# A change to a kernel

A Trainium2 kernel in raw Bass for eight cores. Each change is traced through the code before it is run; then its result is given, and at the end why.

## The inputs

From the reference program:

~~~python
kernel_name = 'mk_dlrm_tower_d1_rec_r8_aa4b4a'
~~~

The reference program's inputs, by name, type and shape, before any split over the cores:

~~~text
dense_ctx: float32 [1024, 16]
ids: int32 [1024, 32]
tbl_0: float32 [12500, 32]
tbl_1: float32 [1000, 32]
tbl_2: float32 [125000, 32]
tbl_3: float32 [1250, 32]
tbl_4: float32 [125000, 32]
tbl_5: float32 [1250, 32]
tbl_6: float32 [1000, 32]
tbl_7: float32 [1250, 32]
tbl_8: float32 [1000, 32]
tbl_9: float32 [125000, 32]
tbl_10: float32 [125000, 32]
tbl_11: float32 [125000, 32]
tbl_12: float32 [1000, 32]
tbl_13: float32 [12500, 32]
tbl_14: float32 [1250, 32]
tbl_15: float32 [12500, 32]
tbl_16: float32 [125000, 32]
tbl_17: float32 [12500, 32]
tbl_18: float32 [12500, 32]
tbl_19: float32 [12500, 32]
tbl_20: float32 [12500, 32]
tbl_21: float32 [1000, 32]
tbl_22: float32 [12500, 32]
tbl_23: float32 [1000, 32]
tbl_24: float32 [12500, 32]
tbl_25: float32 [1250, 32]
tbl_26: float32 [12500, 32]
tbl_27: float32 [1000, 32]
tbl_28: float32 [1250, 32]
tbl_29: float32 [1250, 32]
tbl_30: float32 [1250, 32]
tbl_31: float32 [1250, 32]
W_top1: float32 [272, 512]
b_top1: float32 [512]
W_top2: float32 [512, 256]
b_top2: float32 [256]
W_top3: float32 [256, 1]
L0_rec_filter_0: float32 [1, 1024, 128]
L0_rec_filter_1: float32 [1, 4096, 128]
~~~

## The kernel

This version passes the check below. Parts that the changes do not touch are left out, as marked.

~~~python
from contextlib import ExitStack
import numpy as np
import concourse.bass as bass
from concourse import mybir
P = 128
F32 = mybir.dt.float32
F32R = mybir.dt.float32r
I32 = mybir.dt.int32
U32 = mybir.dt.uint32
ALU = mybir.AluOpType
ACT = mybir.ActivationFunctionType
AX = mybir.AxisListType.X
CORES = 8
BATCH = 1024
FIELDS = 32
DIM = 32
UNITS = 128
DENSE = 16
HID1, HID2 = 512, 256
ROWS = BATCH // CORES
GATHER_ROWS = P // FIELDS
GATHERS = ROWS // GATHER_ROWS
SLABS = 8
SLAB_ROWS = ROWS // SLABS
SLAB_GATHERS = SLAB_ROWS // GATHER_ROWS
COLS = SLAB_ROWS * DIM
TILES = COLS // P
TILE_DIM = DIM // TILES
SHIFTS = P // FIELDS
EARLY = 2
FULL = FIELDS // 2 // SHIFTS
LAST = FULL
LAST_FIELDS = FIELDS // 2
CHUNKS = FULL + 1
PAIR_COLS = FULL * P + LAST_FIELDS
BLOCKS = 3
BLOCK_K = BLOCKS * FIELDS
TWO = 2
FOLDS = FULL + TWO
GROUP = 4
TILE_STEPS = FIELDS // GROUP
STEPS = TILES * TILE_STEPS
MIX_BANKS = 6
ROLES = ["ADADADAD", "ADADAADA"] * 2
FIRST_ROLES = ["ADADAADA", "ADADADAD", "ADADADAD", "ADADAADA"]
LAST_ROLES = ["ADADADAD", "ADADADAD", "ADADADDD", "ADADADAD"]
PROD_TILES = 4
MAX_A = max(r.count("A") for r in FIRST_ROLES + ROLES + LAST_ROLES)
GATHER_AT = [1, 3, 5, 7]
PACE = 2
ALL_TILES = SLABS * TILES
LAST_TILE = ALL_TILES - 1
BY_DMA = ALL_TILES - 2
HALF_SLOTS = 2
def roles(tile):
    of_slab = FIRST_ROLES if tile < TILES else ROLES if tile < ALL_TILES - TILES else LAST_ROLES
    return of_slab[tile % TILES]
def a_steps(tile):
    return [k for k, r in enumerate(roles(tile)) if r == "A"]
def d_steps(tile):
    return [k for k, r in enumerate(roles(tile)) if r == "D"]
def prods_before(tile):
    return sum(len(a_steps(i)) for i in range(tile))
def macs_before(tile):
    return sum(len(d_steps(i)) for i in range(tile)) * GROUP
def additions(tile):
    products = len(a_steps(tile))
    return products - HALF_SLOTS - 1 if tile < BY_DMA else products - 1
def sums_before(tile):
    return sum(additions(i) for i in range(tile))
LEAD = {
    "x0": [29],
    "pairs": [60, 54, 48, 42, 36], "last high": [29], "last low": [26],
    "layer 1": [26, 23, 20, 17, 15], "finish": [12], "low": [11], "sum": [-7],
}
EARLY_LEAD = {
    1: LEAD | {"x0": [28], "multiply": [28, 27, 26, 25, 24], "copy": [26, 24, 22, 20, 18],
               "transpose": [24, 22, 20, 18, 16], "layer 1": [14, 13, 12, 11, 10], "finish": [7], "low": [6],
               "sum": [-17], "pairs": [], "last high": [], "last low": []},
    EARLY: LEAD | {"pairs": [42, 39, 36, 33, 29], "last high": [27], "last low": [25],
                   "multiply": [], "copy": [], "transpose": []},
    EARLY + 1: LEAD | {"pairs": [50, 46, 42, 38], "multiply": [], "copy": [], "transpose": []},
}
LATER_LEAD = LEAD | {"multiply": [], "copy": [], "transpose": []}
FIRST_SUM_AT = 9
SUM2_AT, FIRST_SUM2_AT = 26, 10
ADD_AT, ADD_LAG = 3, 3
WARM_UP = 38
MLP_AFTER = 5
HALVES = 2
HALF_COLS = COLS // HALVES
HALF_TILES = TILES // HALVES
HALF_ROWS = SLAB_ROWS // HALVES
HALF_GATHERS = SLAB_GATHERS // HALVES
HALF_DIM = DIM // HALF_TILES
GROUPS = HALVES + SLABS - 1
VECTOR_COPIES = [1, 3]
W1_HIGH = [0, 2, 6]
W1_HIGH_AT = {0: 6, 2: 7}
W1_LOW = [2, 4, 6]
W1_LOW_AT = {1: [6, 7]}
W0_LAST_AT = 3
W0_HIGH_AT, W0_LOW_AT = 8, 17
MLP_EARLY = [2, 1, 1]
W1_PIECES = 4
PIECE_STEPS = TILE_STEPS // W1_PIECES
SMALL = SLAB_ROWS + HALF_ROWS + HID1 // P + HID2 // P + HID2 // P
def offsets_of_tables(rows):
    first = np.cumsum([0] + rows[:-1])
    return np.tile(first, GATHER_ROWS).astype(np.int32)[:, None]
def fold_rows():
    a, b = np.full((2, P, FOLDS), -1)
    for t in range(FOLDS):
        if t < FULL:
            m, s = np.divmod(np.arange(P), SHIFTS)
            other = (m + s + SHIFTS * t) % FIELDS
            used = np.full(P, True)
        else:
            block, m, which = np.unravel_index(np.arange(P), (P // FIELDS, LAST_FIELDS, TWO))
            other = m + LAST_FIELDS
            used = (block < BLOCKS) & (which == t - FULL)
        a[used, t] = (other * FIELDS + m)[used]
# ... lines 123 to 125 left out
def block_ones():
    column = np.arange(P)[:, None]
    return np.concatenate([column // TILE_DIM == np.arange(SLAB_ROWS), column // HALF_DIM == np.arange(HALF_ROWS)],
                          axis=1).astype(np.float32)
def column_rows():
    order = np.arange(ROWS).reshape(SLABS, SLAB_GATHERS, GATHER_ROWS)
    first = order[0].reshape(HALVES, HALF_GATHERS, GATHER_ROWS).transpose(0, 2, 1)
    return np.concatenate([first.reshape(-1), order[1:].transpose(0, 2, 1).reshape(-1)])
def group_of(tile):
    return tile // HALF_TILES if tile < TILES else HALVES - 1 + tile // TILES
def copied_by(n, half, t):
    if n > 0:
        return "scalar", HALVES * (CHUNKS - len(VECTOR_COPIES)) + (n - 1) * CHUNKS + t + 1
    mine = [c for c in range(CHUNKS) if (c in VECTOR_COPIES) == (t in VECTOR_COPIES)]
    return "vector" if t in VECTOR_COPIES else "scalar", half * len(mine) + mine.index(t) + 1
def turned_before(n):
    return 0 if n <= 0 else (HALVES + n - 1) * CHUNKS
def wait(engine, semaphore, count):
    if count > 0:
        engine.wait_ge(semaphore, count)
def due(step, work):
    for n in range(1, SLABS):
        for part, lead in enumerate(EARLY_LEAD.get(n, LATER_LEAD)[work]):
            if n * STEPS - lead == step and (work != "pairs" or part < chunks(n)):
                if not work.startswith("last") or has_last(n):
                    yield n, part
def gathers_before(tile):
    return min((EARLY + 1) * SLAB_GATHERS + PACE * min(tile, TILES) + max(tile - TILES, 0), GATHERS)
def has_last(n):
    return n >= EARLY and (n - EARLY) % TWO == 0
def chunks(n):
    return CHUNKS if has_last(n) else FULL
def pairs_before(n):
    return sum(chunks(m) for m in range(EARLY, n))
def lasts_before(n):
    return sum(has_last(m) for m in range(EARLY, n))
def cur1_before(n):
    return 0 if n <= 0 else HALVES + n - 1
def bank_taken(step):
    tile, k = divmod(step, TILE_STEPS)
    if k in a_steps(tile):
        return "A", prods_before(tile) + a_steps(tile).index(k) + 1
    return "D", macs_before(tile) + (d_steps(tile).index(k) + 1) * GROUP
def build_program(nc, dense_t, ids_t, table, folds_in, tails_in, last_folds_in, w1_in, small_in,
                  top1_in, top1_d_in, top2_in, out):
    ctx = ExitStack()
    with ctx:
        def sb(name, shape, dt=F32):
            return ctx.enter_context(nc.sbuf_tensor(name, shape, dt))
        def ps(name):
            return ctx.enter_context(nc.psum_tensor(name, [P, 512], F32))
        def sem(name):
            return ctx.enter_context(nc.semaphore(name))
# ... lines 179 to 181 left out
        x0 = sb("x0", [P, SLABS - EARLY, TILES, FIELDS])
        x0_twice = sb("x0_twice", [P, EARLY, TILES, 2 * FIELDS])
        turning = sb("turning", [P, TILES, PAIR_COLS])
        ident = sb("ident", [P, P])
# ... lines 186 to 202 left out
        prod = sb("prod", [P, PROD_TILES, MAX_A, GROUP * UNITS])
        w1_raw = prod[:, 2:4, :, :].rearrange("p t a c -> p (t a c)")
        part = sb("part", [P, 2, GROUP * UNITS])
        folded = sb("folded", [P, 2 * UNITS])
        cur2 = sb("cur2", [P, 2, UNITS])
# ... lines 208 to 224 left out
        sums_ps = ps("sums_ps")
        acc2_ps = sums_ps[:, ROWS:ROWS + UNITS]
        scratch = nc.dram_tensor("fields_scratch", (SLABS, 2 * FIELDS, COLS), F32, kind="Internal").ap()
        ids_loaded = sem("ids_loaded")
        idx_ready = sem("idx_ready")
        gathered_half = [sem(f"gathered_half{i}") for i in range(HALVES)]
# ... lines 231 to 259 left out
        prods_done = sem("prods_done")
        macs_done = sem("macs_done")
        slots_added = [sem(f"slots_added{i}") for i in range(2)]
        sums_done = sem("sums_done")
        folds_done = sem("folds_done")
        last_added = sem("last_added")
        last_folded = sem("last_folded")
# ... lines 267 to 278 left out
        STEP_COLS = GROUP * UNITS
        row, slab = COLS, 2 * FIELDS * COLS
        PIECE_COLS = PIECE_STEPS * STEP_COLS
        N_MLP = 4
        def by_tile(ap):
            return ap.rearrange("p (j b d) -> p b j d", b=SLAB_ROWS, d=TILE_DIM)
        def by_row(ap):
            return ap.rearrange("p (b j d) -> p b j d", j=TILES, d=TILE_DIM)
        def mlp_bank(c):
            return mix[(SLABS * STEPS + c) % MIX_BANKS]
        def half_cols(half):
            return slice(half * HALF_COLS, (half + 1) * HALF_COLS)
        def half_by_tile(ap):
            return ap.rearrange("p (j b d) -> p b j d", b=HALF_ROWS, d=HALF_DIM)
        def half_by_row(ap):
            return ap.rearrange("p (b j d) -> p b j d", b=HALF_ROWS, d=HALF_DIM)
        def half_bank(half):
            return (layer1_ps if half == 0 else sums_ps)[:, 0:HALF_COLS]
        def landing(half, t):
            return mix[(half * CHUNKS + t) % MIX_BANKS][:, 0:HALF_COLS]
        def tiles_of(n, half):
            return slice(half * HALF_TILES, (half + 1) * HALF_TILES) if n == 0 else slice(0, TILES)
        def scale_of(n, j, h):
            return x0_twice[:, n, j, h:h + 1] if n < EARLY else x0[:, n - EARLY, j, h:h + 1]
        def x0_pairs(n, half, t):
            tiles = tiles_of(n, half)
            count = tiles.stop - tiles.start
            first = (n * TILES + tiles.start) * 2 * FIELDS
            row_of = [EARLY * TILES * 2 * FIELDS, P]
            by_tiles = [2 * FIELDS, count]
            if t < FULL:
                one = bass.AP(x0_twice, first, [row_of, by_tiles, [1, FIELDS], [0, SHIFTS]])
# ... lines 311 to 318 left out
        def _(sp):
            def read_w1(i):
                cols = slice(i * PIECE_COLS, (i + 1) * PIECE_COLS)
                sp.dma_start(w1_raw[:, cols], w1_in[i, :, :]).then_inc(w1_loaded[i], 16)
            def write_fields(n):
                sp.wait_ge(gathered[n], 16 * SLAB_GATHERS)
                for copy in range(2):
                    rows = scratch[n, copy * FIELDS:(copy + 1) * FIELDS, :]
                    sp.dma_start(rows.rearrange("f (r g d) -> r f g d", r=GATHER_ROWS, d=DIM),
                                 land[:, n * SLAB_GATHERS:(n + 1) * SLAB_GATHERS, :]
                                 ).then_inc(scratch_written[n], 16)
            def fields(n, first, *dims):
                return bass.AP(scratch.tensor, n * slab + first * row, [*dims, [1, COLS]])
            def read_windows(n):
                sp.wait_ge(scratch_written[n], 16 * 2)
                wait(sp, pairs_ready, pairs_before(n - 1))
                sp.dma_start(base[:, n % 2, :],
                             fields(n, 0, [row, FIELDS], [0, SHIFTS])).then_inc(window_loaded[n], 16)
                for t in range(FULL):
                    sp.dma_start(window[:, n % 2, t, :],
                                 fields(n, SHIFTS * t, [row, FIELDS], [row, SHIFTS])).then_inc(window_loaded[n], 16)
            def read_last(n):
                two = [0 if n + 1 == SLABS else slab, TWO]
                if n + 1 < SLABS:
                    sp.wait_ge(scratch_written[n + 1], 16 * 2)
                for to, first in ((base_last, 0), (window_last, LAST_FIELDS)):
                    for block in range(BLOCKS):
                        sp.dma_start(to[block * FIELDS:(block + 1) * FIELDS, n // TWO % 2, :],
                                     fields(n, first, [row, LAST_FIELDS], two)).then_inc(last_loaded[n], 16)
            sp.dma_start(ids_sb[:], ids_t).then_inc(ids_loaded, 16)
            sp.wait_ge(ids_loaded, 16)
            sp.dma_start(folds[:], folds_in).then_inc(fold_loaded, 16)
            sp.dma_start(tails[:], tails_in).then_inc(fold_loaded, 16)
            sp.wait_ge(gathered_half[0], 16 * HALF_GATHERS)
            read_w1(0)
            sp.wait_ge(gathered_half[1], 16 * HALF_GATHERS)
            for i in range(1, W1_PIECES):
                read_w1(i)
            sp.dma_start(last_folds[:], last_folds_in).then_inc(last_fold_loaded, 16)
            sp.dma_start(small[:], small_in).then_inc(small_loaded, 16)
            for n in range(EARLY, SLABS):
                if has_last(n):
                    write_fields(n)
                read_windows(n)
                if has_last(n):
                    if n + 1 < SLABS:
                        write_fields(n + 1)
                    read_last(n)
                if n == MLP_AFTER:
                    sp.dma_start(dense[:], dense_t).then_inc(mlp_loaded, 16)
                    sp.dma_start(top1[:], top1_in).then_inc(mlp_loaded, 16)
                    sp.dma_start(top1_d[:], top1_d_in).then_inc(mlp_loaded, 16)
                    sp.dma_start(top2[:], top2_in).then_inc(mlp_loaded, 16)
            sp.wait_ge(y_ready, 1)
            sp.dma_start(out, y_sb[:]).then_inc(stored, 16)
            sp.wait_ge(stored, 16)
        @block.gpsimd
        def _(pool):
            def gather(g):
                nc.gpsimd.indirect_dma_start(
                    out=land[:, g, :], out_offset=None, in_=table,
                    in_offset=bass.IndirectOffsetOnAxis(ap=idx[:, g:g + 1].bitcast(U32), axis=0),
                ).then_inc(gathered_half[g // HALF_GATHERS] if g < SLAB_GATHERS else gathered[g // SLAB_GATHERS], 16)
            def add_product(tile, i):
                products = len(a_steps(tile))
                mine = [prod[:, tile % PROD_TILES, a, :] for a in range(products)]
                total = part[:, tile % 2, :]
                if i == 0:
                    wait(pool, folds_done, 2 * (tile - 2) + 1)
                else:
                    pool.wait_ge(sums_done, sums_before(tile) + i)
                if i + 2 < products:
                    pool.wait_ge(prods_done, prods_before(tile) + i + 3)
                    nc.gpsimd.tensor_tensor(total, mine[1] if i == 0 else total, mine[i + 2],
                                            ALU.add).then_inc(sums_done, 1)
                else:
                    pool.wait_ge(macs_done, macs_before(tile + 1))
                    nc.gpsimd.tensor_tensor(total, total, mine[0], ALU.add).then_inc(sums_done, 1)
            def fold(tile, i):
                if i == 0:
                    wait(pool, folds_done, 2 * tile)
                    pool.wait_ge(sums_done, sums_before(tile + 1))
                    nc.gpsimd.tensor_tensor(folded[:], part[:, tile % 2, 0:2 * UNITS], part[:, tile % 2, 2 * UNITS:],
                                            ALU.add).then_inc(folds_done, 1)
                else:
                    pool.wait_ge(folds_done, 2 * tile + 1)
                    wait(pool, acc2_added, tile - 1)
                    nc.gpsimd.tensor_tensor(cur2[:, tile % 2, :], folded[:, 0:UNITS], folded[:, UNITS:],
                                            ALU.add).then_inc(folds_done, 1)
            def add_slots(tile):
                slots = prod[:, tile % PROD_TILES, 0:2 * HALF_SLOTS, :].rearrange("p a c -> p (a c)")
                half = HALF_SLOTS * GROUP * UNITS
                pool.wait_ge(prods_done, prods_before(tile) + 2 * HALF_SLOTS)
                pool.wait_ge(macs_done, macs_before(tile + 1))
                nc.gpsimd.dma_start(slots[:, 0:half], slots[:, half:], accum_op=ALU.add
                                    ).then_inc(slots_added[tile % 2], 16)
            def add_rest(tile):
                mine = [prod[:, tile % PROD_TILES, a, :] for a in range(len(a_steps(tile)))]
                total = part[:, tile % 2, :]
                pool.wait_ge(slots_added[tile % 2], 16 * (tile // 2 + 1))
                wait(pool, folds_done, 2 * (tile - 2) + 1)
                nc.gpsimd.tensor_tensor(total, mine[0], mine[1], ALU.add).then_inc(sums_done, 1)
                for i, more in enumerate(mine[2 * HALF_SLOTS:]):
                    pool.wait_ge(prods_done, prods_before(tile) + 2 * HALF_SLOTS + i + 1)
                    pool.wait_ge(sums_done, sums_before(tile) + i + 1)
                    nc.gpsimd.tensor_tensor(total, total, more, ALU.add).then_inc(sums_done, 1)
                for i in range(2):
                    fold(tile, i)
            def add_up_last():
                add_rest(BY_DMA - 1)
                for i in range(additions(BY_DMA)):
                    add_product(BY_DMA, i)
                for i in range(2):
                    fold(BY_DMA, i)
            nc.gpsimd.memset(ident[:], 0.0).then_inc(ident_steps, 1)
            pool.wait_ge(ident_steps, 1)
            nc.gpsimd.affine_select(out=ident[:], in_=ident[:], compare_op=ALU.not_equal, fill=1.0,
                                    base=0, pattern=[[-1, P]], channel_multiplier=1).then_inc(ident_steps, 1)
            pool.wait_ge(ids_loaded, 16)
            nc.gpsimd.tensor_tensor(idx[:], ids_sb[:, 0:GATHERS],
                                    ids_sb[:, GATHERS:GATHERS + 1].to_broadcast([P, GATHERS]),
                                    ALU.add).then_inc(idx_ready, 1)
            pool.wait_ge(idx_ready, 1)
            for g in range(SLAB_GATHERS):
                gather(g)
            pool.wait_ge(fold_loaded, 16 * 2)
            nc.gpsimd.tensor_tensor(w0[:, 0:FULL, :], folds[:, 0, :, :], folds[:, 1, :, :], ALU.add).then_inc(w0_ready, 1)
            pool.wait_ge(multiplied, CHUNKS)
            gather(SLAB_GATHERS)
            pool.wait_ge(multiplied, HALVES * CHUNKS)
            gather(SLAB_GATHERS + 1)
            pool.wait_ge(transposed, HALVES * CHUNKS)
            gather(SLAB_GATHERS + 2)
            pool.wait_ge(layer1_done, HALVES)
            gather(SLAB_GATHERS + 3)
            for i, step in enumerate(GATHER_AT):
                pool.wait_ge(mix_done, step + 1)
                gather(EARLY * SLAB_GATHERS + i)
            for tile in range(BY_DMA):
                add_slots(tile)
                if tile > 0:
# ... lines 460 to 464 left out
        def _(act):
            def round_w1(k):
                cols = slice(k * STEP_COLS, (k + 1) * STEP_COLS)
                act.wait_ge(w1_loaded[k // PIECE_STEPS], 16)
                nc.scalar.activation(w1_hi[:, cols], w1_raw[:, cols], ACT.Copy).then_inc(w1_high, 1)
            def round_w0():
                act.wait_ge(w0_ready, 3)
                nc.scalar.activation(w0_last[:], w0[0:BLOCK_K, FULL:, :], ACT.Copy).then_inc(w0_high, 1)
            def multiply(n, s):
                j, k = divmod(s, TILE_STEPS)
                tile = n * TILES + j
                i = a_steps(tile).index(k)
                if s == a_steps(tile)[0] and n >= EARLY:
                    act.wait_ge(x0_ready, n - EARLY + 1)
                if i == 0:
                    before = tile - PROD_TILES
                    wait(act, sums_done, sums_before(before + 1))
                act.wait_ge(mix_done, n * STEPS + s + 1)
                for u in range(GROUP):
                    cols = slice(u * UNITS, (u + 1) * UNITS)
                    h = k * GROUP + u
                    op = nc.scalar.activation(prod[:, tile % PROD_TILES, i, cols],
                                              mix[(n * STEPS + s) % MIX_BANKS][:, cols],
                                              ACT.Copy, scale=scale_of(n, j, h))
                op.then_inc(prods_done, 1)
            def round_last(n):
                act.wait_ge(pairs_ready, pairs_before(n) + CHUNKS)
                wait(act, layer1_done, cur1_before(n) if n > EARLY else 0)
                nc.scalar.activation(pairs_last[:], pairs[0:BLOCK_K, n % 2, LAST, :], ACT.Copy).then_inc(last_high, 1)
            def copy_pairs(n, half, t):
                act.wait_ge(transposed, turned_before(n) + half * CHUNKS + t + 1)
                k = P if t < FULL else LAST_FIELDS
                cols, came = (half_cols(half), landing(half, t)) if n == 0 else (slice(0, COLS), layer1_ps[:])
                nc.scalar.activation(pairs[0:k, n, t, cols], came[0:k, :], ACT.Copy).then_inc(copied_scalar, 1)
            def finish_first(half):
                came = half_bank(half)
                act.wait_ge(layer1_done, half + 1)
                nc.scalar.activation(cur1_hi[:, 0, half_cols(half)], came, ACT.Relu)
                nc.scalar.activation(half_by_row(cur1[:, half_cols(half)]), half_by_tile(came),
                                     ACT.Relu).then_inc(cur1_ready, 1)
            def finish_layer1(n):
                act.wait_ge(layer1_done, cur1_before(n) + 1)
                wait(act, mix_done, (n - 1) * STEPS)
                nc.scalar.activation(cur1_hi[:, n % 2, :], layer1_ps[:], ACT.Relu)
                act.wait_ge(sum1_ready, n)
                nc.scalar.activation(by_row(cur1[:]), by_tile(layer1_ps[:]), ACT.Relu).then_inc(cur1_ready, 1)
# ... lines 511 to 537 left out
            act.wait_ge(sum2_done, GROUPS)
            nc.scalar.activation(sum2[:], sums_ps[:, 0:ROWS], ACT.Copy).then_inc(sum2_ready, 1)
            act.wait_ge(small_loaded, 16)
            for c in range(0, HID1 // P, 2):
# ... lines 542 to 550 left out
        def _(dve):
            def low_w1(k):
                cols = slice(k * STEP_COLS, (k + 1) * STEP_COLS)
                dve.wait_ge(w1_high, k + 1)
                nc.vector.tensor_tensor(w1_lo[:, cols], w1_raw[:, cols], w1_hi[:, cols].bitcast(F32),
                                        ALU.subtract).then_inc(w1_low, 1)
            def low_w0():
                dve.wait_ge(w0_high, 1)
                low = slice(2 * FIELDS, 3 * FIELDS)
                nc.vector.tensor_tensor(w0_last[low, :, :], w0[low, FULL:, :], w0_last[low, :, :].bitcast(F32),
                                        ALU.subtract).then_inc(w0_low, 1)
            def transpose_twice(n, half):
                if n == 0:
                    dve.wait_ge(gathered_half[half], 16 * HALF_GATHERS)
                else:
                    dve.wait_ge(gathered[n], 16 * SLAB_GATHERS)
                tiles = tiles_of(n, half)
                mine = land[:, n * SLAB_GATHERS + tiles.start:n * SLAB_GATHERS + tiles.stop, :]
                mine = mine.rearrange("p g (j d) -> p j g d", j=tiles.stop - tiles.start)
                for copy in range(2):
                    nc.vector.transpose(x0_twice[:, n, tiles, copy * FIELDS:(copy + 1) * FIELDS],
                                        mine).then_inc(x0_twice_ready, 1)
            def transpose_x0(n):
                if n < EARLY:
                    transpose_twice(n, 0)
                    return
                dve.wait_ge(gathered[n], 16 * SLAB_GATHERS)
                mine = land[:, n * SLAB_GATHERS:(n + 1) * SLAB_GATHERS, :]
                nc.vector.transpose(x0[:, n - EARLY, :, :],
                                    mine.rearrange("p g (j d) -> p j g d", j=TILES)).then_inc(x0_ready, 1)
            def multiply_columns(n, half, t):
                if t == 0:
                    dve.wait_ge(x0_twice_ready, 2 * (half + 1 if n == 0 else cur1_before(n) + 1))
                    wait(dve, transposed, turned_before(n))
                to, one, other = x0_pairs(n, half, t)
                nc.vector.tensor_tensor(to, one, other, ALU.mult).then_inc(multiplied, 1)
            def copy_first_pairs(half, t):
                dve.wait_ge(transposed, half * CHUNKS + t + 1)
                nc.vector.tensor_copy(pairs[:, 0, t, half_cols(half)], landing(half, t)).then_inc(copied_vector, 1)
            def multiply_pairs(n, i):
                if i == 0:
# ... lines 592 to 596 left out
                else:
                    dve.wait_ge(last_loaded[n], 16 * 2 * BLOCKS)
                    two = n // TWO % 2
                    wait(dve, last_low, lasts_before(n))
                    nc.vector.tensor_tensor(by_tile(pairs[0:BLOCK_K, n % 2, LAST, :]), by_row(window_last[:, two, :]),
                                            by_row(base_last[:, two, :]), ALU.mult).then_inc(pairs_ready, 1)
            def split_last(n):
                dve.wait_ge(last_high, lasts_before(n) + 1)
                low = slice(FIELDS, 2 * FIELDS)
                nc.vector.tensor_tensor(pairs_last[low, :], pairs[low, n % 2, LAST, :],
                                        pairs_last[low, :].bitcast(F32), ALU.subtract).then_inc(last_low, 1)
            def split_first(half):
                cols = half_cols(half)
                dve.wait_ge(cur1_ready, half + 1)
                nc.vector.scalar_tensor_tensor(cur1_lo[:, 0, cols], half_bank(half), 0.0,
                                               cur1_hi[:, 0, cols].bitcast(F32),
                                               ALU.max, ALU.subtract).then_inc(lo_ready, 1)
            def split_low(n):
                dve.wait_ge(cur1_ready, cur1_before(n + 1))
                wait(dve, mix_done, (n - 1) * STEPS)
                nc.vector.scalar_tensor_tensor(cur1_lo[:, n % 2, :], layer1_ps[:], 0.0,
                                               cur1_hi[:, n % 2, :].bitcast(F32),
                                               ALU.max, ALU.subtract).then_inc(lo_ready, 1)
            def sum_layer1(n):
                dve.wait_ge(cur1_ready, cur1_before(n + 1))
                nc.vector.tensor_reduce(sum1[:, n * SLAB_ROWS:(n + 1) * SLAB_ROWS],
                                        cur1[:].rearrange("p (b d) -> p b d", d=DIM), AX,
                                        ALU.add).then_inc(sum1_ready, 1)
            def multiply_add(n, s):
                j, k = divmod(s, TILE_STEPS)
# ... lines 627 to 629 left out
                    dve.wait_ge(x0_ready, n - EARLY + 1)
                if i == 0:
                    dve.wait_ge(prods_done, prods_before(tile) + 1)
                dve.wait_ge(mix_done, n * STEPS + s + 1)
                for u in range(GROUP):
                    cols = slice(u * UNITS, (u + 1) * UNITS)
                    h = k * GROUP + u
                    so_far = prod[:, tile % PROD_TILES, 0, cols]
                    if i > 0:
                        dve.wait_ge(macs_done, macs_before(tile) + (i - 1) * GROUP + u + 1)
                    nc.vector.scalar_tensor_tensor(so_far, mix[(n * STEPS + s) % MIX_BANKS][:, cols],
                                                   scale_of(n, j, h), so_far,
                                                   ALU.mult, ALU.add).then_inc(macs_done, 1)
            def add_tile(tile):
                group = group_of(tile)
                first = tile == 0 or group_of(tile - 1) < group
                last = tile == LAST_TILE or group_of(tile + 1) > group
                so_far = acc2_ps
                to = acc2[:, group % 2, :] if last or tile == LAST_TILE - 1 else acc2_ps
                if tile == LAST_TILE:
                    dve.wait_ge(last_summed, 1)
                    cur2_tile = layer1_ps[:, 0:UNITS]
                    so_far = to
                else:
                    dve.wait_ge(folds_done, 2 * (tile + 1))
                    cur2_tile = cur2[:, tile % 2, :]
                if first:
                    wait(dve, sum2_done, group)
                    nc.vector.tensor_scalar(to, cur2_tile, 0.0, None, ALU.max).then_inc(acc2_added, 1)
                else:
                    dve.wait_ge(acc2_added, tile)
                    nc.vector.scalar_tensor_tensor(to, cur2_tile, 0.0, so_far, ALU.max, ALU.add).then_inc(acc2_added, 1)
            def fold_last():
                added = part[:, LAST_TILE % 2, :]
                mine = [prod[:, LAST_TILE % PROD_TILES, a, :] for a in range(len(a_steps(LAST_TILE)))]
                dve.wait_ge(folds_done, 2 * (LAST_TILE - 2) + 1)
                dve.wait_ge(prods_done, prods_before(ALL_TILES))
                for i, more in enumerate(mine[2:]):
                    if i > 0:
                        dve.wait_ge(last_added, i)
                    nc.vector.tensor_tensor(added, mine[1] if i == 0 else added, more, ALU.add).then_inc(last_added, 1)
                dve.wait_ge(last_added, len(mine) - 2)
                dve.wait_ge(folds_done, 2 * LAST_TILE)
                nc.vector.tensor_tensor(folded[:], added[:, 0:2 * UNITS], added[:, 2 * UNITS:],
                                        ALU.add).then_inc(last_folded, 1)
                dve.wait_ge(last_folded, 1)
                nc.vector.tensor_tensor(cur2[:, LAST_TILE % 2, :], folded[:, 0:UNITS], folded[:, UNITS:],
                                        ALU.add).then_inc(last_folded, 1)
            def turn_half(half):
                transpose_twice(0, half)
                for t in range(CHUNKS):
                    multiply_columns(0, half, t)
            def copy_half(half):
                for t in VECTOR_COPIES:
                    copy_first_pairs(half, t)
            turn_half(0)
            dve.wait_ge(fold_loaded, 16 * 2)
            nc.vector.tensor_tensor(w0_tail[:], tails[:, 0, :], tails[:, 1, :], ALU.add).then_inc(w0_ready, 1)
            copy_half(0)
            turn_half(1)
            for k in range(W1_LOW[0]):
                low_w1(k)
            copy_half(1)
            split_first(0)
            for k in range(W1_LOW[0], W1_LOW[1]):
                low_w1(k)
            split_first(1)
            for k in range(W1_LOW[1], W1_LOW[2]):
                low_w1(k)
            for n in range(SLABS):
                for s in range(STEPS):
                    j, k = divmod(s, TILE_STEPS)
                    tile = n * TILES + j
                    if k in d_steps(tile):
                        multiply_add(n, s)
                    for late in W1_LOW_AT.get(n * STEPS + s, []):
                        low_w1(late)
                    if k == ADD_AT and tile >= ADD_LAG:
                        add_tile(tile - ADD_LAG)
                    for later, _ in due(n * STEPS + s, "x0"):
                        transpose_x0(later)
                    if n * STEPS + s == W0_LAST_AT:
                        dve.wait_ge(last_fold_loaded, 16)
                        nc.vector.tensor_tensor(w0[:, FULL:, :], last_folds[:, 0, :, :], last_folds[:, 1, :, :],
                                                ALU.add).then_inc(w0_ready, 1)
                    if n * STEPS + s == W0_LOW_AT:
                        low_w0()
                    if n * STEPS + s == FIRST_SUM_AT:
                        sum_layer1(0)
                    for later, t in due(n * STEPS + s, "multiply"):
                        multiply_columns(later, 0, t)
                    for later, i in due(n * STEPS + s, "pairs"):
                        multiply_pairs(later, i)
                    for later, _ in due(n * STEPS + s, "last low"):
                        split_last(later)
                    for later, _ in due(n * STEPS + s, "low"):
                        split_low(later)
                    for later, _ in due(n * STEPS + s, "sum"):
                        sum_layer1(later)
            for tile in range(ALL_TILES - ADD_LAG, LAST_TILE - 1):
                add_tile(tile)
            fold_last()
            add_tile(LAST_TILE - 1)
            add_tile(LAST_TILE)
            dve.wait_ge(small_loaded, 16)
            for c in range(1, HID1 // P, 2):
                dve.wait_ge(mlp_done, c + 1)
                nc.vector.tensor_scalar(h1[:, c, :], mlp_bank(c)[:, 0:ROWS], bias1[:, c:c + 1], 0.0,
                                        ALU.add, ALU.max).then_inc(h1_vector, 1)
            dve.wait_ge(mlp_done, HID1 // P + 2)
            nc.vector.tensor_scalar(h2[:, 1, :], mlp_bank(HID1 // P + 1)[:, 0:ROWS], bias2[:, 1:2], 0.0,
                                    ALU.add, ALU.max).then_inc(h2_vector, 1)
        @block.tensor
        def _(pe):
            def wait_copied(n, half, t):
                who, count = copied_by(n, half, t)
                pe.wait_ge(copied_vector if who == "vector" else copied_scalar, count)
            def transpose_columns(n, half, t):
                pe.wait_ge(multiplied, turned_before(n) + half * CHUNKS + t + 1)
                if n > 0 and t == 0:
                    pe.wait_ge(lo_ready, cur1_before(n))
                elif n > 0:
                    wait_copied(n, half, t - 1)
                elif half * CHUNKS + t >= MIX_BANKS:
                    wait_copied(0, 0, half * CHUNKS + t - MIX_BANKS)
                tiles = tiles_of(n, half)
                came = landing(half, t) if n == 0 else layer1_ps[:]
                k = P if t < FULL else LAST_FIELDS
                for i in range(tiles.stop - tiles.start):
                    op = nc.tensor.transpose(came[0:k, i * P:(i + 1) * P],
                                             turning[:, tiles.start + i, t * P:t * P + k], ident[:])
                op.then_inc(transposed, 1)
            def filter0(t):
                return w0[:, t, :] if t < FULL else w0_tail[:]
            def first_layer1(half, t):
                wait_copied(0, half, t)
                k = P if t < FULL else LAST_FIELDS
                op = nc.tensor.matmul(half_bank(half), filter0(t), pairs[0:k, 0, t, half_cols(half)],
                                      start=(t == 0), stop=(t == LAST))
                if t == LAST:
                    op.then_inc(layer1_done, 1)
            def layer1(n, t):
                if n < EARLY:
                    if t == 0:
                        wait_copied(n, 0, LAST)
                    k = P if t < FULL else LAST_FIELDS
                    op = nc.tensor.matmul(layer1_ps[:], filter0(t), pairs[0:k, n, t, :], start=(t == 0), stop=(t == LAST))
                    if t == LAST:
                        op.then_inc(layer1_done, 1)
                    return
                if t == 0:
                    pe.wait_ge(lo_ready, cur1_before(n))
                if t < FULL:
                    pe.wait_ge(pairs_ready, pairs_before(n) + t + 1)
                    nc.tensor.matmul(layer1_ps[:], filter0(t), pairs[:, n % 2, t, :], start=(t == 0), stop=False)
                else:
                    pe.wait_ge(last_low, lasts_before(n + 1))
                    nc.tensor.matmul(layer1_ps[:], w0_last[:, (n - EARLY) % TWO, :], pairs_last[:],
                                     start=False, stop=True).then_inc(layer1_done, 1)
            def layer2(n, s):
                j, k = divmod(s, TILE_STEPS)
                step = n * STEPS + s
                if n == 0 and k == 0 and j % HALF_TILES == 0:
                    pe.wait_ge(lo_ready, j // HALF_TILES + 1)
                elif s == 0:
                    pe.wait_ge(lo_ready, cur1_before(n + 1))
                if n == 0 and j == 0:
                    pe.wait_ge(w1_low, k + 1)
                if step >= MIX_BANKS:
                    who, count = bank_taken(step - MIX_BANKS)
                    pe.wait_ge(prods_done if who == "A" else macs_done, count)
                bank = mix[step % MIX_BANKS]
                hi, lo = cur1_hi[:, n % 2, j * P:(j + 1) * P], cur1_lo[:, n % 2, j * P:(j + 1) * P]
                cols = slice(k * STEP_COLS, (k + 1) * STEP_COLS)
                nc.tensor.matmul(bank[:], hi, w1_hi[:, cols], start=True, stop=False)
                nc.tensor.matmul(bank[:], hi, w1_lo[:, cols], start=False, stop=False)
                nc.tensor.matmul(bank[:], lo, w1_hi[:, cols], start=False, stop=True).then_inc(mix_done, 1)
            def sum_layer2(group):
                if group < HALVES:
                    tiles, rows, first, count = (group + 1) * HALF_TILES, ones[:, SLAB_ROWS:], group * HALF_ROWS, HALF_ROWS
                else:
                    slab = group - HALVES + 1
                    tiles, rows, first, count = (slab + 1) * TILES, ones[:, 0:SLAB_ROWS], slab * SLAB_ROWS, SLAB_ROWS
                pe.wait_ge(acc2_added, tiles)
                nc.tensor.matmul(sums_ps[:, first:first + count], acc2[:, group % 2, :], rows,
                                 start=True, stop=True).then_inc(sum2_done, 1)
            pe.wait_ge(ident_steps, 2)
            for _ in range(WARM_UP):
                nc.tensor.transpose(sums_ps[:, 0:P], ident[:], ident[:])
            for half in range(HALVES):
                for t in range(CHUNKS):
                    transpose_columns(0, half, t)
                if half == 0:
                    pe.wait_ge(w0_ready, 2)
                for t in range(CHUNKS):
                    first_layer1(half, t)
            for n in range(SLABS):
                for s in range(STEPS):
                    for later, t in due(n * STEPS + s, "transpose"):
                        transpose_columns(later, 0, t)
                    for later, t in due(n * STEPS + s, "layer 1"):
                        if later == EARLY and t == 0:
                            pe.wait_ge(w0_low, 1)
                        layer1(later, t)
                    if n == 1 and s == FIRST_SUM2_AT:
                        pe.wait_ge(small_loaded, 16)
                        sum_layer2(0)
                    if n > 0 and s == SUM2_AT:
                        sum_layer2(HALVES - 2 + n)
                    layer2(n, s)
            def mlp1(c, part, weights, moving):
                return nc.tensor.matmul(mlp_bank(c)[:, 0:ROWS], weights, moving, start=(part == 0), stop=(part == 2))
            def begin_mlp1(chunks):
                for c in chunks:
                    who, count = bank_taken(SLABS * STEPS - MIX_BANKS + c)
                    pe.wait_ge(prods_done if who == "A" else macs_done, count)
                    mlp1(c, 0, top1[:, 0, hidden1[c]], sum1[:])
                    mlp1(c, 1, top1_d[:, hidden1[c]], dense[:])
            def sum_last_tile():
                total = layer1_ps[:, 0:UNITS]
                for u in range(GROUP):
                    pe.wait_ge(macs_done, macs_before(ALL_TILES) - GROUP + u + 1)
                    nc.tensor.matmul(total, ident[:], prod[:, LAST_TILE % PROD_TILES, 0, u * UNITS:(u + 1) * UNITS],
                                     start=(u == 0), stop=False)
                begin_mlp1(range(begun[1], begun[2]))
                pe.wait_ge(last_folded, 2)
                nc.tensor.matmul(total, ident[:], cur2[:, LAST_TILE % 2, :],
                                 start=False, stop=True).then_inc(last_summed, 1)
            hidden1 = [slice(c * P, (c + 1) * P) for c in range(HID1 // P)]
            pe.wait_ge(mlp_loaded, 16 * N_MLP)
            pe.wait_ge(sum1_ready, SLABS)
            pe.wait_ge(lo_ready, cur1_before(SLABS))
            begun = np.cumsum([0] + MLP_EARLY)
            begin_mlp1(range(begun[0], begun[1]))
            sum_last_tile()
            sum_layer2(GROUPS - 1)
            begin_mlp1(range(begun[2], begun[3]))
            pe.wait_ge(sum2_ready, 1)
            for c, units in enumerate(hidden1):
                mlp1(c, 2, top1[:, 1, units], sum2[:]).then_inc(mlp_done, 1)
            pe.wait_ge(prods_done, prods_before(ALL_TILES))
            pe.wait_ge(macs_done, macs_before(ALL_TILES))
            for i in range(HID1 // P):
                pe.wait_ge(h1_scalar if i % 2 == 0 else h1_vector, i // 2 + 1)
                for c in range(HID2 // P):
                    op = nc.tensor.matmul(mlp_bank(HID1 // P + c)[:, 0:ROWS], top2[:, i, c * P:(c + 1) * P], h1[:, i, :],
# ... lines 876 to 878 left out
            for i in range(HID2 // P):
                pe.wait_ge(h2_scalar if i == 0 else h2_vector, 1)
                op = nc.tensor.matmul(layer1_ps[0:1, 0:ROWS], top3[:, i:i + 1], h2[:, i, :],
                                      start=(i == 0), stop=(i == HID2 // P - 1))
            op.then_inc(mlp_done, 1)
def kernel(**inputs):
# ... lines 885 to 917 left out
    for name, a in shared.items():
        ap[name] = nc.dram_tensor(f"in_{name}", a.shape, mybir.dt.from_np(a.dtype), kind="ExternalInput").ap()
    for name, a in split.items():
        ap[name] = nc.dram_tensor(f"in_{name}", a.shape[1:], mybir.dt.from_np(a.dtype), kind="ExternalInput").ap()
    out = nc.dram_tensor("out_y", (1, ROWS), F32, kind="ExternalOutput").ap()
# ... lines 923 to 930 left out
~~~

## The check

Each version is built for the chip and then run in the instruction-level simulator with its race detector on. The run must end, and the outputs must be finite and agree with the reference within bounds. A version can fail by a data race, a semaphore race, a deadlock, NaN or inf, wrong values, a read of memory that it has not written, or a refusal by the build. The simulator fills memory that was never written with NaN and refuses most reads of bytes that still belong to an earlier tile.

## Change 1, to the kernel above

~~~diff
--- before.py
+++ after.py
@@ -74,8 +74,8 @@
     "layer 1": [26, 23, 20, 17, 15], "finish": [12], "low": [11], "sum": [-7],
 }
 EARLY_LEAD = {
-    1: LEAD | {"x0": [28], "multiply": [28, 27, 26, 25, 24], "copy": [26, 24, 22, 20, 18],
-               "transpose": [24, 22, 20, 18, 16], "layer 1": [14, 13, 12, 11, 10], "finish": [7], "low": [6],
+    1: LEAD | {"x0": [27], "multiply": [27, 25, 23, 21, 19], "copy": [24, 22, 20, 18, 16],
+               "transpose": [22, 20, 18, 17, 15], "layer 1": [13, 12, 11, 10, 9], "finish": [7], "low": [6],
                "sum": [-17], "pairs": [], "last high": [], "last low": []},
     EARLY: LEAD | {"pairs": [42, 39, 36, 33, 29], "last high": [27], "last low": [25],
                    "multiply": [], "copy": [], "transpose": []},
@@ -85,7 +85,7 @@
 FIRST_SUM_AT = 9
 SUM2_AT, FIRST_SUM2_AT = 26, 10
 ADD_AT, ADD_LAG = 3, 3
-WARM_UP = 38
+WARM_UP = [36, 6, 6]
 MLP_AFTER = 5
 HALVES = 2
 HALF_COLS = COLS // HALVES
@@ -95,7 +95,7 @@
 HALF_DIM = DIM // HALF_TILES
 GROUPS = HALVES + SLABS - 1
 VECTOR_COPIES = [1, 3]
-W1_HIGH = [0, 2, 6]
+W1_HIGH = [2, 4, 6]
 W1_HIGH_AT = {0: 6, 2: 7}
 W1_LOW = [2, 4, 6]
 W1_LOW_AT = {1: [6, 7]}
@@ -346,13 +346,13 @@
                         sp.dma_start(to[block * FIELDS:(block + 1) * FIELDS, n // TWO % 2, :],
                                      fields(n, first, [row, LAST_FIELDS], two)).then_inc(last_loaded[n], 16)
             sp.dma_start(ids_sb[:], ids_t).then_inc(ids_loaded, 16)
-            sp.wait_ge(ids_loaded, 16)
+            read_w1(0)
             sp.dma_start(folds[:], folds_in).then_inc(fold_loaded, 16)
             sp.dma_start(tails[:], tails_in).then_inc(fold_loaded, 16)
             sp.wait_ge(gathered_half[0], 16 * HALF_GATHERS)
-            read_w1(0)
+            read_w1(1)
             sp.wait_ge(gathered_half[1], 16 * HALF_GATHERS)
-            for i in range(1, W1_PIECES):
+            for i in range(2, W1_PIECES):
                 read_w1(i)
             sp.dma_start(last_folds[:], last_folds_in).then_inc(last_fold_loaded, 16)
             sp.dma_start(small[:], small_in).then_inc(small_loaded, 16)
@@ -426,10 +426,13 @@
                     fold(tile, i)
             def add_up_last():
                 add_rest(BY_DMA - 1)
-                for i in range(additions(BY_DMA)):
+                add_product(BY_DMA, 0)
+                pool.wait_ge(folds_done, 2 * (LAST_TILE - 2) + 1)
+                pool.wait_ge(prods_done, prods_before(LAST_TILE) + 3)
+                mine = [prod[:, LAST_TILE % PROD_TILES, a, :] for a in range(1, 3)]
+                nc.gpsimd.tensor_tensor(part[:, LAST_TILE % 2, :], mine[0], mine[1], ALU.add).then_inc(last_added, 1)
+                for i in range(1, additions(BY_DMA)):
                     add_product(BY_DMA, i)
-                for i in range(2):
-                    fold(BY_DMA, i)
             nc.gpsimd.memset(ident[:], 0.0).then_inc(ident_steps, 1)
             pool.wait_ge(ident_steps, 1)
             nc.gpsimd.affine_select(out=ident[:], in_=ident[:], compare_op=ALU.not_equal, fill=1.0,
@@ -651,7 +654,10 @@
                     cur2_tile = layer1_ps[:, 0:UNITS]
                     so_far = to
                 else:
-                    dve.wait_ge(folds_done, 2 * (tile + 1))
+                    if tile == BY_DMA:
+                        dve.wait_ge(last_folded, 4)
+                    else:
+                        dve.wait_ge(folds_done, 2 * (tile + 1))
                     cur2_tile = cur2[:, tile % 2, :]
                 if first:
                     wait(dve, sum2_done, group)
@@ -659,22 +665,25 @@
                 else:
                     dve.wait_ge(acc2_added, tile)
                     nc.vector.scalar_tensor_tensor(to, cur2_tile, 0.0, so_far, ALU.max, ALU.add).then_inc(acc2_added, 1)
+            def fold_down(tile, so_far):
+                added = part[:, tile % 2, :]
+                wait(dve, last_folded, so_far)
+                nc.vector.tensor_tensor(folded[:], added[:, 0:2 * UNITS], added[:, 2 * UNITS:],
+                                        ALU.add).then_inc(last_folded, 1)
+                dve.wait_ge(last_folded, so_far + 1)
+                nc.vector.tensor_tensor(cur2[:, tile % 2, :], folded[:, 0:UNITS], folded[:, UNITS:],
+                                        ALU.add).then_inc(last_folded, 1)
             def fold_last():
                 added = part[:, LAST_TILE % 2, :]
-                mine = [prod[:, LAST_TILE % PROD_TILES, a, :] for a in range(len(a_steps(LAST_TILE)))]
-                dve.wait_ge(folds_done, 2 * (LAST_TILE - 2) + 1)
+                last = len(a_steps(LAST_TILE)) - 1
                 dve.wait_ge(prods_done, prods_before(ALL_TILES))
-                for i, more in enumerate(mine[2:]):
-                    if i > 0:
-                        dve.wait_ge(last_added, i)
-                    nc.vector.tensor_tensor(added, mine[1] if i == 0 else added, more, ALU.add).then_inc(last_added, 1)
-                dve.wait_ge(last_added, len(mine) - 2)
-                dve.wait_ge(folds_done, 2 * LAST_TILE)
-                nc.vector.tensor_tensor(folded[:], added[:, 0:2 * UNITS], added[:, 2 * UNITS:],
-                                        ALU.add).then_inc(last_folded, 1)
-                dve.wait_ge(last_folded, 1)
-                nc.vector.tensor_tensor(cur2[:, LAST_TILE % 2, :], folded[:, 0:UNITS], folded[:, UNITS:],
-                                        ALU.add).then_inc(last_folded, 1)
+                dve.wait_ge(last_added, 1)
+                nc.vector.tensor_tensor(added, added, prod[:, LAST_TILE % PROD_TILES, last, :], ALU.add).then_inc(last_added, 1)
+                dve.wait_ge(last_added, 2)
+                dve.wait_ge(folds_done, 2 * BY_DMA)
+                fold_down(LAST_TILE, 0)
+                dve.wait_ge(sums_done, sums_before(BY_DMA + 1))
+                fold_down(BY_DMA, 2)
             def turn_half(half):
                 transpose_twice(0, half)
                 for t in range(CHUNKS):
@@ -682,13 +691,13 @@
             def copy_half(half):
                 for t in VECTOR_COPIES:
                     copy_first_pairs(half, t)
+            for k in range(W1_LOW[0]):
+                low_w1(k)
             turn_half(0)
             dve.wait_ge(fold_loaded, 16 * 2)
             nc.vector.tensor_tensor(w0_tail[:], tails[:, 0, :], tails[:, 1, :], ALU.add).then_inc(w0_ready, 1)
             copy_half(0)
             turn_half(1)
-            for k in range(W1_LOW[0]):
-                low_w1(k)
             copy_half(1)
             split_first(0)
             for k in range(W1_LOW[0], W1_LOW[1]):
@@ -814,8 +823,10 @@
                 nc.tensor.matmul(sums_ps[:, first:first + count], acc2[:, group % 2, :], rows,
                                  start=True, stop=True).then_inc(sum2_done, 1)
             pe.wait_ge(ident_steps, 2)
-            for _ in range(WARM_UP):
-                nc.tensor.transpose(sums_ps[:, 0:P], ident[:], ident[:])
+            for landed, count in enumerate(WARM_UP):
+                wait(pe, gathered_half[0], 16 * landed)
+                for _ in range(count):
+                    nc.tensor.transpose(sums_ps[:, 0:P], ident[:], ident[:])
             for half in range(HALVES):
                 for t in range(CHUNKS):
                     transpose_columns(0, half, t)
~~~

### Trace

1. Hunks in diff order.
- `EARLY_LEAD[1]`: new leads for slab 1 (x0, multiply, copy, transpose, layer 1); touches `x0_twice`, `turning`, `layer1_ps`, `pairs`.
- `WARM_UP` becomes `[36, 6, 6]`; `W1_HIGH` becomes `[2, 4, 6]`.
- SP: the `ids_loaded` wait is removed, `read_w1(0)` moves to its place, and `read_w1(1)` moves between the two half waits.
- Pool `add_up_last`: one add for tile 31 into `part[:, 1]`, incrementing `last_added`; both folds of tile 30 are removed.
- DVE `add_tile(30)` waits `last_folded` 4.
- DVE `fold_down` and `fold_last`: folds of tiles 31 and 30 through `folded` and `cur2`.
- DVE: the first two `low_w1` calls move before `turn_half(0)`.
- PE: warm-up transposes into `sums_ps[:, 0:P]`, with waits on `gathered_half[0]`.

2. Slab 1 leads. STEPS = 4*8 = 32, so x0 falls on step 5; multiply on 5, 7, 9, 11, 13; copy on 8, 10, 12, 14, 16; transpose on 10, 12, 14, 15, 17; layer 1 on 19 to 23; finish on 25; low on 26. Can ACT, waiting at step 8 for PE's transpose at step 10, block PE? `layer2` at step 9 needs `bank_taken(3)`, which ACT or DVE finished before step 8. In the middle, the copy at 12 needs the transpose at 14, and PE's step 13 needs bank step 7. Last: copy at 16, transpose at 17, PE's step 16 needs step 10. No cycle. `wait_copied(n, half, t - 1)` at step 12 needs the copy at 8, and at step 17 the copy at 14. Closed.

3. Are slab 1's buffers still ordered? `multiply_columns(1, 0, 0)` keeps `wait(dve, transposed, turned_before(n))`, count 10, so `turning` is free. The first transpose keeps `pe.wait_ge(lo_ready, cur1_before(n))`, 2, and layer 1 keeps its wait for the last copy. `transpose_twice` keeps the full wait on `gathered[1]`, 64. Finish at ACT step 25 needs `sum1_ready` 1, which DVE gives at step 9. Closed.

4. SP. `ids_loaded` is still waited by Pool before it reads `ids_sb`. `read_w1(0)` writes `w1_raw`, a part of `prod` tiles 2 and 3 that nothing uses earlier. Piece 0 holds k = 0 and 1, and its reader waits `w1_loaded[0]`, a semaphore of its own. Pieces 1 to 3 likewise. ACT's first product in tile 2 is at step 16, after `mix_done` 17, and PE's steps 0 to 7 waited `w1_low` up to 8. Closed.

5. The moved `low_w1(0)` and `low_w1(1)` wait `w1_high` 1 and 2 on DVE before `turn_half(0)`. Does ACT round those two before it needs a half-0 transpose? If it did not, there would be a cycle: ACT waits for `transposed`, PE for `multiplied`, DVE for `w1_high`. The ACT order is in omitted lines 511 to 537. `W1_HIGH[0]` went from 0 to 2 together with this move, but the place where that entry is used is not printed. This stays open and is not counted as a fault.

6. Pool tail. Tile 30 is `"ADADADDD"`: 3 products, 2 additions. `add_product(30, 0)` adds slots 1 and 2 into `part[:, 0]`. The new add writes `part[:, 1]` after `folds_done` 2*29+1 = 59, which is the completion of fold (29, 0), its last reader. Tile 31 is `"ADADADAD"`: 4 products, and slots 1 and 2 are ready at `prods_before(31) + 3`. `add_product(30, 1)` then waits `sums_before(30) + 1` and the macs of tile 30. All operands are SBUF, legal for Pool.

7. DVE tail. `last_added` is 1 from Pool; DVE waits for it, adds slot 3 (`last = 3`) after all of `prods_done`, increments to 2 and waits 2. `dve.wait_ge(folds_done, 2 * BY_DMA)` is 60, exactly the folds of tiles 0 to 29, so `folded` is no longer in Pool's hands. `fold_down(31, 0)` raises `last_folded` to 1 and 2. The wait for `sums_before(31)` covers both tile 30 sums. `fold_down(30, 2)` waits 2 before it overwrites `folded`, then raises to 3 and 4.

8. Readers: `add_tile(30)` waits 4 and reads `cur2[:, 0]`; PE waits 2 and reads `cur2[:, 1]`. `cur2[:, 0]` was last read by `add_tile(28)` and `cur2[:, 1]` by `add_tile(29)`, both earlier on DVE than the add of step 7 that raises `last_added` to 2, which DVE waits for before both folds. `add_tile(29)` itself waits 60, and Pool gives 60 without needing anything from the DVE tail. No deadlock here.

9. PE warm-up. The loop issues 36 transposes with no wait (count 0), then `wait_ge(gathered_half[0], 16)` and 6 more, then `wait_ge(gathered_half[0], 32)` and 6 more. Who increments? SLAB_GATHERS = 4 and HALF_GATHERS = 2, so `gathered_half[g // HALF_GATHERS]` gets 16 from `gather(0)` and 16 from `gather(1)`. Pool issues these in `for g in range(SLAB_GATHERS): gather(g)` with no wait between them.

10. Can the count 16 be met by more than one set of increments? Both indirect DMAs are in flight on the one semaphore. The Trainium skill's "DMA: Bandwidth & Descriptors" says that completion on the engines is independent, and that with two DMAs sharing a semaphore a lower threshold can be filled by the later one's increments. So 16 may be gather 0, gather 1 or a mixture. The value 32 is unambiguous, and it is the only value that the printed code waited for here before. Elsewhere partial progress has separate semaphores: `w1_loaded[i]`, and `slots_added[tile % 2]`.

11. Does anything printed close that wait? The 6 transposes behind it read `ident` and write `sums_ps`, not `land`, so no data depends on it and values stay right. That removes a data race, but not the ambiguity of the wait itself: no line orders `gather(1)` after `gather(0)` completes, or after PE's wait. The check names exactly this kind of wait.

12. Is the warm-up otherwise safe? `sums_ps` is first used for results by `half_bank(1)`, later on PE, with `start=True` at t = 0. The waits need only Pool, its DMAs and SP's load of `ids_sb`, and Pool reaches the gathers without PE. No hang.

13. Weighing. The tail, the slab 1 schedule and the SP reorder close. The ACT placement of step 5 is open, since the deciding lines are omitted. The fault found is PE's wait for 16 on `gathered_half[0]` with two unordered gathers in flight, present on every schedule and met at the very start. The forecast is a semaphore race; the main doubt is whether the detector reports it when no data hangs on the wait.

Verdict before the run: it fails with a semaphore race (chance of passing: 23 in 100).

### Result

The version failed with a semaphore race.

~~~text
SemaphoreRace: PE (I-2773) waits for semaphore $102 gathered_half0 >= 16, which can be met by Pool (I-161) (incremented it to 16) and also by Pool (I-164) (incremented it to 32): on hardware the wait may pass after either.
~~~

## Trying a fix

Steps 9 to 11 found it. PE (I-2773) waits for `gathered_half0` >= 16, while Pool's I-161 and I-164, the first two gathers, share it unordered. Gather 0 needs its own semaphore; that keeps the first-landing pacing and Pool's unpaced issue, with the pair's readers waiting for both.

~~~diff
--- before.py
+++ after.py
@@ -229,4 +229,5 @@
         idx_ready = sem("idx_ready")
         gathered_half = [sem(f"gathered_half{i}") for i in range(HALVES)]
+        first_gathered = sem("first_gathered")
         gathered = [None] + [sem(f"gathered{n}") for n in range(1, SLABS)]
         scratch_written = [sem(f"scratch_written{n}") for n in range(SLABS)]
@@ -350,5 +351,6 @@
             sp.dma_start(folds[:], folds_in).then_inc(fold_loaded, 16)
             sp.dma_start(tails[:], tails_in).then_inc(fold_loaded, 16)
-            sp.wait_ge(gathered_half[0], 16 * HALF_GATHERS)
+            sp.wait_ge(first_gathered, 16)
+            sp.wait_ge(gathered_half[0], 16 * (HALF_GATHERS - 1))
             read_w1(1)
             sp.wait_ge(gathered_half[1], 16 * HALF_GATHERS)
@@ -379,5 +381,6 @@
                     out=land[:, g, :], out_offset=None, in_=table,
                     in_offset=bass.IndirectOffsetOnAxis(ap=idx[:, g:g + 1].bitcast(U32), axis=0),
-                ).then_inc(gathered_half[g // HALF_GATHERS] if g < SLAB_GATHERS else gathered[g // SLAB_GATHERS], 16)
+                ).then_inc(first_gathered if g == 0 else gathered_half[g // HALF_GATHERS] if g < SLAB_GATHERS
+                           else gathered[g // SLAB_GATHERS], 16)
             def add_product(tile, i):
                 products = len(a_steps(tile))
@@ -565,5 +568,7 @@
             def transpose_twice(n, half):
                 if n == 0:
-                    dve.wait_ge(gathered_half[half], 16 * HALF_GATHERS)
+                    if half == 0:
+                        dve.wait_ge(first_gathered, 16)
+                    dve.wait_ge(gathered_half[half], 16 * (HALF_GATHERS - 1 if half == 0 else HALF_GATHERS))
                 else:
                     dve.wait_ge(gathered[n], 16 * SLAB_GATHERS)
@@ -824,6 +829,7 @@
                                  start=True, stop=True).then_inc(sum2_done, 1)
             pe.wait_ge(ident_steps, 2)
-            for landed, count in enumerate(WARM_UP):
-                wait(pe, gathered_half[0], 16 * landed)
+            for landed, count in zip([None, first_gathered, gathered_half[0]], WARM_UP):
+                if landed is not None:
+                    pe.wait_ge(landed, 16)
                 for _ in range(count):
                     nc.tensor.transpose(sums_ps[:, 0:P], ident[:], ident[:])
~~~

Gather 0 alone raises `first_gathered` to 16 and gather 1 alone raises `gathered_half[0]` to 16, so each wait has one possible source. SP and DVE wait for both before going on. A left-out line that still waits for 32 on `gathered_half[0]` would hang, and the ACT order of step 5 could hide a deadlock. Both look unlikely; the tail counts close. Chance of passing: 86 in 100.

The patched version passed the check.

The diff makes the split: `first_gathered` counts `gather(0)` alone and `gathered_half[0]` counts `gather(1)` alone, and the simulator reports nothing further; the patched version was not run on a chip. The patch cures the fault. It keeps all three warm-up portions, and Pool still issues the first four gathers with no wait between them, at the price of one more semaphore and one more wait each on SP and on DVE's half-0 path. The printed code shows no other place to mend. The slab 1 leads and the tail folds passed together and were not tested alone.

## Why change 1 failed

The deciding rule is in the Trainium skill's "DMA: Bandwidth & Descriptors": two DMAs in flight on one semaphore can fill a lower threshold between them. Before the change the warm-up had no wait, and the printed waits on this semaphore asked for the full 32.

On a chip this wait would only change pacing. The transposes behind it read `ident` and write `sums_ps[:, 0:P]`, never `land`, and the DVE reader of the gathered rows waits for 32 itself. By the code only the checker objects; a chip was not run.

The trace in hindsight. The forecast before the first run was right, and by the real cause. Steps 9 and 10 decided it, and step 11 rightly kept the missing data dependence apart from the ambiguous wait. Step 5 rested on left-out lines, the ACT order behind `W1_HIGH[0]`. The patched version keeps that move, the slab 1 leads and the tail folds, so that doubt is settled for the simulator. The doubt in step 13, whether the detector reports a wait with no data behind it, is settled by the message: it does. No second fault showed.

To carry over. When a change adds a wait on a semaphore that several DMAs increment, find the increments that the threshold does not count. Each of them must be ordered after the wait, or after the increments that the wait does count. Where neither holds, as with DMAs in flight together, only the threshold that needs all of them is unambiguous, even where the wait merely paces an engine. Where one landing has to be told from the others, give that DMA a semaphore of its own.
